# A change to a kernel

A Trainium2 kernel in raw Bass. Each change is traced through the code before it is run; then its result is given, and at the end why.

## The kernel

This version passes the check below. Lines that stand in the diff are not repeated here, as marked.

~~~python
import concourse.bass as bass
# ... lines 2 to 8 stand in the diff
    P = 128
    B, _, KT, T = x.shape
    OT = KT
    G = params.shape[2]
    NA = w1.shape[0]
    NL = la.shape[0]
    R2 = b2n.shape[2]
    R3 = a3.shape[0] // NA
    R = R2 + R3
    D = KT * P
    HALF = KT // 2
# ... lines 20 to 32 stand in the diff
            return ctx.enter_context(nc.sbuf_tensor(name, shape, dt))
        def pb(name):
            return ctx.enter_context(nc.psum_tensor(name, [P, 512], f32))
        def sem(name):
# ... lines 37 to 54 stand in the diff
        negtop = sb("negtop", [P, 8])
        rdelta = sb("rdelta", [P, G])
# ... lines 57 to 64 stand in the diff
        ul0 = sb("ul0", [P, D], f32r)
        va = sb("va", [P, KT, R2])
        vg = sb("vg", [P, KT, R3])
        vh = sb("vh", [P, KT, P], f32r)
        vl = sb("vl", [P, KT, P], f32r)
        lowh = sb("lowh", [P, T], f32r)
        lows = sb("lows", [P, T], f32r)
        b3s = w1b[:, OT - 1, :].rearrange("p (k r) -> p k r", k=KT)
# ... lines 73 to 85 stand in the diff
        small_in = sem("small_in")
        stage_in = [sem(f"stage_in{c}") for c in range(2)]
        u_in = sem("u_in")
# ... lines 89 to 94 stand in the diff
        mask_ready = sem("mask_ready")
        u_ready = sem("u_ready")
        clamped = sem("clamped")
# ... lines 98 to 105 stand in the diff
        vl_ready = sem("vl_ready")
        uh_ready = sem("uh_ready")
        ul_ready = sem("ul_ready")
        low_done = sem("low_done")
        lowh_ready = sem("lowh_ready")
        lows_ready = sem("lows_ready")
        d_done = sem("d_done")
        dmask_ready = sem("dmask_ready")
        g_done = sem("g_done")
        g_ready = sem("g_ready")
        e_done = sem("e_done")
        e_ready = sem("e_ready")
        w2h_ready = sem("w2h_ready")
        w2l_ready = sem("w2l_ready")
        block = ctx.enter_context(nc.Block())
        def chunk(t, c):
# ... lines 122 to 129 stand in the diff
                cut = slice(c * HALF, (c + 1) * HALF)
                sp.dma_start(xin[:, cut, :], x[bass.ds(b, 1), :, cut, :].rearrange("b p k t -> (b p) k t")) \
                    .then_inc(x_in[c], 16)
            def load_w1(a, j):
                sp.dma_start(w1b[:, 2 * j:2 * j + 2, :],
                             w1[bass.ds(a, 1), :, 2 * j:2 * j + 2, :].rearrange("a p j n -> (a p) j n")) \
                    .then_inc(w1_in[j], 16)
            def load_uv(a, lab):
                for r in (0, DUP):
                    sp.dma_start(ua[r:r + R2, :], e_dram[bass.ds(a, 1)].rearrange("a r n -> (a r) n")) \
                        .then_inc(u_in, 16)
                    sp.dma_start(ua[r + R2:r + R, :], a3[bass.ds(a * R3, R3), :]).then_inc(u_in, 16)
                sp.dma_start(va[:, :, :], la[bass.ds(lab, 1)].rearrange("a p k r -> (a p) k r")) \
                    .then_inc(v_in, 16)
                sp.dma_start(vg[:, :, :], g_dram[bass.ds(a, 1)].rearrange("a p k r -> (a p) k r")) \
                    .then_inc(v_in, 16)
            def ids_of(b):
                a = sp.value_load(ids_a[0:1, bass.ds(b, 1)], min_val=0, max_val=NA - 1)
# ... lines 148 to 169 stand in the diff
                else:
# ... lines 171 to 194 stand in the diff
                    load_x(b + 2, 0)
                sp.wait_ge(vl_ready, 4 * (b + 1))
# ... lines 197 to 203 stand in the diff
                    load_x(b + 2, 1)
            with sp.Fori(0, LAST - 1) as b:
# ... lines 206 to 231 stand in the diff
                        act.wait_ge(y_cut, 2 * b + c)
# ... lines 233 to 253 stand in the diff
                nc.scalar.activation(lowh[:, :], low_bank[:, 0:T], ACT.Copy, scale=lscale[:, 0:1]) \
# ... lines 255 to 283 stand in the diff
                if s % G:
                    dve.wait_ge(y_ready, STEPS * b + s)
                    n = MASKS * b + s - s // G
                    dve.wait_ge(clamped, n)
# ... lines 288 to 311 stand in the diff
            def cut_y(b, c):
                dve.wait_ge(y_ready, STEPS * b + G * (c + 1))
                nc.vector.scalar_tensor_tensor(ycut, absx[:, :], top[:, G - 1:G], y[:, :],
# ... lines 315 to 340 stand in the diff
                dve.wait_ge(uh_ready, b + 1)
                nc.vector.tensor_tensor(ul0[0:DUP, :], ua[0:DUP, :], uhh[0:DUP, :].bitcast(f32),
                                        ALU.subtract).then_inc(ul_ready, 1)
            def split_low(b):
                dve.wait_ge(lowh_ready, 2 * (b + 1))
                nc.vector.scalar_tensor_tensor(lows[DUP:P, :], low_bank[DUP:P, 0:T], lscale[DUP:P, 0:1],
# ... lines 347 to 355 stand in the diff
            nc.vector.tensor_scalar(ylow[:, :], par[:, 2, :], -1.0, None, ALU.mult).then_inc(par_step, 1)
            nc.vector.tensor_scalar(yhigh[:, :], par[:, 2, :], -1.0, TOP_LEVEL, ALU.mult, ALU.add) \
                .then_inc(par_step, 1)
            dve.wait_ge(par_step, 4)
# ... lines 360 to 488 stand in the diff
    import concourse.bacc as bacc
    from concourse.bass_utils import run_bass_kernel_spmd
    P = 128
    x = np.asarray(inputs["x"])
    B, T, D = x.shape
    KT = D // P
    w1 = np.asarray(inputs["L1_cond_weight"])
    w2 = np.asarray(inputs["L2_cond_W"])
    la = np.asarray(inputs["L2_cond_lora_A"])
    b2 = np.asarray(inputs["L2_cond_lora_B_w"])
    a3 = np.asarray(inputs["L3_cond_A"])
    b3 = np.asarray(inputs["L3_cond_B"])
    NA, NL, R2, R3 = w1.shape[0], la.shape[0], la.shape[2], a3.shape[2]
    params = np.stack([np.asarray(inputs[n]) for n in
                       ("condB_thresholds", "condB_deltas", "condB_zeropoints")])
    row = np.arange(P)
    arrays = {
        "x": x.reshape(B, T, KT, P).transpose(0, 3, 2, 1),
        "params": np.broadcast_to(params, (P,) + params.shape),
        "w1": w1.reshape(NA, KT, P, KT, P).transpose(0, 4, 1, 3, 2).reshape(NA, P, KT, D),
        "w2t": w2.reshape(KT, P, KT, P).transpose(0, 3, 2, 1).reshape(KT, P, D),
        "w2n": w2.reshape(KT, P, KT, P).transpose(2, 1, 0, 3).reshape(KT, P, D),
        "b3t": b3.reshape(NA * R3, KT, P).transpose(2, 1, 0),
        "b2n": b2.reshape(KT, P, R2).transpose(1, 0, 2),
        "b2r": np.tile(b2.T, (P // R2, 1)),
        "a3": a3.transpose(0, 2, 1).reshape(NA * R3, D),
        "la": la.reshape(NL, KT, P, R2).transpose(0, 2, 1, 3),
# ... lines 516 to 531 stand in the diff
~~~

## The check

Each version is built for the chip and then run in the instruction-level simulator with its race detector on. The run must end, and the outputs must be finite and agree with the reference within bounds. A version can fail by a data race, a semaphore race, a deadlock, NaN or inf, wrong values, a read of memory that it has not written, or a refusal by the build. The simulator fills memory that was never written with NaN and refuses most reads of bytes that still belong to an earlier tile.

## Change 1, to the kernel above

~~~diff
--- before.py
+++ after.py
@@ -2,7 +2,7 @@
 from concourse import mybir
 from contextlib import ExitStack
 def quantised_residual_adapter_stack(nc, x, params, w1, w2t, w2n, b3t, b2n, b2r, a3, la, ids_b, ids_a,
-                                     own_rows, low_scale, out, e_dram, g_dram):
+                                     own_rows, low_scale, ident, out, e_dram, g_dram):
     f32, f32r, bf16, i16 = mybir.dt.float32, mybir.dt.float32r, mybir.dt.bfloat16, mybir.dt.int16
     ALU = mybir.AluOpType
     ACT = mybir.ActivationFunctionType
@@ -20,13 +20,14 @@
     CH = HALF * T
     TOP_LEVEL = 63.0
     MAGIC = 1.5 * 2.0 ** 23
-    BANKS = 4
-    TILES = 2 * OT
+    PAIRS = OT // 2
+    OUT_BANKS = 2
     STEPS = 2 * G
     MASKS = STEPS - 2
     DUP = 64
     EH = NA * R2 // P
     LAST = B - 1
+    TQ, MK = 2, 4
     ctx = ExitStack()
     with ctx:
         def sb(name, shape, dt=f32):
@@ -37,18 +38,18 @@
             return ctx.enter_context(nc.semaphore(name))
         xin = sb("xin", [P, KT, T])
         x1 = sb("x1", [P, KT, T])
-        x2 = sb("x2", [P, KT, T])
+        x2 = sb("x2", [P, 2, 2 * T])
         x2h = sb("x2h", [P, KT, T], f32r)
         x2l = sb("x2l", [P, KT, T], f32r)
-        outb = sb("outb", [P, OT, T])
+        outb = sb("outb", [P, PAIRS, 2 * T])
         w1b = sb("w1b", [P, OT, KT * P])
         w2h = sb("w2h", [P, OT, KT * P], f32r)
         w2l = sb("w2l", [P, OT, KT * P], f32r)
         stage = sb("stage", [P, 2, KT * P])
         absx = sb("absx", [P, CH])
-        tq = sb("tq", [P, 2, CH])
+        tq = sb("tq", [P, TQ, CH])
         uq = sb("uq", [P, 2, CH])
-        mask = sb("mask", [P, 2, CH], bf16)
+        mask = sb("mask", [P, MK, CH], bf16)
         y = sb("y", [P, CH])
         par = sb("par", [P, 3, G])
         top = sb("top", [P, 8])
@@ -57,8 +58,10 @@
         ylow = sb("ylow", [P, G])
         yhigh = sb("yhigh", [P, G])
         magic = sb("magic", [P, 1])
+        top_spare = sb("top_spare", [P, 2])
         lscale = sb("lscale", [P, 1])
         rows = sb("rows", [P, NA])
+        eye = sb("eye", [P, P])
         dmask = sb("dmask", [P, NA, R2])
         ua = sb("ua", [P, D])
         uhh = sb("uhh", [P, D], f32r)
@@ -73,13 +76,13 @@
         b2s = w1b[:, OT - 2, 0:KT * R2].rearrange("p (k r) -> p k r", k=KT)
         ycut = uq[:, 1, :]
         gsb = ua[:, :].rearrange("p (a k r) -> p a k r", a=NA, k=KT)
-        a3s = outb[:, 0:HALF, :].rearrange("p k t -> p (k t)")
-        b2rep = outb[:, HALF:KT, :].rearrange("p k t -> p (k t)")
-        esb = x2[:, :, :].rearrange("p (h k) t -> p h (k t)", h=EH)
-        bank = [pb(f"bank{i}") for i in range(BANKS)]
+        a3s = outb[:, 0:2, :].rearrange("p j t -> p (j t)")
+        b2rep = outb[:, 2:4, :].rearrange("p j t -> p (j t)")
+        esb = x2
+        x2_bank = [pb(f"x2_bank{i}") for i in range(PAIRS)]
+        out_bank = [pb(f"out_bank{i}") for i in range(OUT_BANKS)]
         low_bank = pb("low_bank")
-        g_bank = [pb(f"g_bank{i}") for i in range(2)]
-        e_bank = pb("e_bank")
+        de_bank = pb("de_bank")
         par_in = sem("par_in")
         x_in = [sem(f"x_in{c}") for c in range(2)]
         w1_in = [sem(f"w1_in{j}") for j in range(OT // 2)]
@@ -89,6 +92,7 @@
         v_in = sem("v_in")
         store_done = [sem(f"store_done{c}") for c in range(2)]
         pads = sem("pads")
+        ua_zero = sem("ua_zero")
         par_step = sem("par_step")
         abs_ready = sem("abs_ready")
         t_ready = sem("t_ready")
@@ -98,8 +102,12 @@
         y_ready = sem("y_ready")
         y_cut = sem("y_cut")
         x1_ready = sem("x1_ready")
-        tile_done = sem("tile_done")
-        banks_free = sem("banks_free")
+        pair_done = sem("pair_done")
+        x2_ready = sem("x2_ready")
+        out_ready = sem("out_ready")
+        e_out = [sem(f"e_out{i}") for i in range(2)]
+        eye_in = sem("eye_in")
+        diag_ready = sem("diag_ready")
         x2h_ready = sem("x2h_ready")
         x2l_ready = sem("x2l_ready")
         vh_ready = sem("vh_ready")
@@ -122,8 +130,10 @@
             return t[:, c * HALF:(c + 1) * HALF, :].rearrange("p k t -> p (k t)")
         def group_of(s):
             return G - 1 - s % G
-        def tiles_read(n):
-            return BANKS + n
+        def x2_pairs(n):
+            return PAIRS + n
+        def out_pairs(n):
+            return OUT_BANKS + n
         @block.sync
         def _(sp):
             def load_x(b, c):
@@ -148,22 +158,30 @@
                 lab = sp.value_load(ids_b[0:1, bass.ds(b, 1)], min_val=0, max_val=NL - 1)
                 return a, lab
             def store(b, c):
-                cut = slice(c * HALF, (c + 1) * HALF)
-                sp.dma_start(out[bass.ds(b, 1), :, cut, :].rearrange("b p k t -> (b p) k t"),
-                             outb[:, cut, :]).then_inc(store_done[c], 16)
+                sp.dma_start(out[bass.ds(b, 1), :, 2 * c:2 * c + 2, :].rearrange("b p j t -> (b p) j t"),
+                             outb[:, 2 * c:2 * c + 2, :]).then_inc(store_done[c], 16)
             sp.dma_start(par[:, :, :], params[:, :, :]).then_inc(par_in, 16)
             load_x(0, 0)
+            for dst, src in ((b3s, b3t), (b2s, b2n), (rows[:, :], own_rows), (lscale[:, :], low_scale),
+                             (a3s, a3), (b2rep, b2r)):
+                sp.dma_start(dst, src).then_inc(small_in, 16)
             load_x(0, 1)
-            for dst, src in ((b3s, b3t), (b2s, b2n), (a3s, a3), (b2rep, b2r), (rows[:, :], own_rows),
-                             (lscale[:, :], low_scale)):
-                sp.dma_start(dst, src).then_inc(small_in, 16)
+            sp.dma_start(eye[:, :], ident[:, :]).then_inc(eye_in, 16)
             a0, lab0 = ids_of(0)
+            def store_e(e, done):
+                h, n = divmod(e, 2)
+                sp.wait_ge(e_ready, e + 1)
+                sp.dma_start(e_dram.rearrange("(h a) r n -> h (a r) n", h=EH)[h, :, n * 512:(n + 1) * 512],
+                             esb[:, e % 2, :]).then_inc(done, 16)
             for i in range(KT):
                 if i >= 2:
                     sp.wait_ge(g_done, i - 1)
                 sp.dma_start(stage[:, i % 2, :], w2n[i, :, :]).then_inc(stage_in[i % 2], 16)
-                if i % 2 == 1 and i // 2 < OT // 2 - 1:
+                if i % 2 == 1 and i // 2 < PAIRS - 1:
                     load_w1(a0, i // 2)
+                e = i - (KT - 2 * EH + 1)
+                if e >= 0:
+                    store_e(e, e_out[e % 2])
             for i in range(OT):
                 if i < 2:
                     sp.wait_ge(g_done, KT - 1 + i)
@@ -171,24 +189,25 @@
                     sp.wait_ge(w2l_ready, i - 1)
                 sp.dma_start(stage[:, i % 2, :], w2t[i, :, :]).then_inc(stage_in[i % 2], 16)
                 if i == 1:
-                    sp.wait_ge(g_ready, KT)
-                    load_w1(a0, OT // 2 - 1)
+                    sp.wait_ge(x1_ready, 1)
+                    load_x(1, 0)
+                    sp.wait_ge(g_ready, 2)
                     sp.dma_start(g_dram.rearrange("a p k r -> p a k r"), gsb[:, :, :, :]) \
                         .then_inc(store_done[0], 16)
-                    sp.wait_ge(e_ready, 2 * EH)
-                    sp.dma_start(e_dram.rearrange("(h a) r n -> (a r) h n", h=EH), esb) \
-                        .then_inc(store_done[1], 16)
-            sp.wait_ge(store_done[0], 16)
-            sp.wait_ge(store_done[1], 16)
-            sp.wait_ge(pads, 4)
-            load_uv(a0, lab0)
-            for c in range(2):
-                sp.wait_ge(x1_ready, c + 1)
-                load_x(1, c)
+                    load_w1(a0, PAIRS - 1)
+                    store_e(2 * EH - 1, store_done[1])
+                    sp.wait_ge(store_done[0], 16)
+                    sp.wait_ge(store_done[1], 16)
+                    sp.wait_ge(e_out[0], 32)
+                    sp.wait_ge(e_out[1], 16)
+                    sp.wait_ge(ua_zero, 1)
+                    load_uv(a0, lab0)
+            sp.wait_ge(x1_ready, 2)
+            load_x(1, 1)
             def next_batch(b, ahead):
                 a, lab = ids_of(b + 1)
-                for j in range(OT // 2):
-                    sp.wait_ge(tile_done, TILES * b + 2 * j + 2)
+                for j in range(PAIRS):
+                    sp.wait_ge(pair_done, 2 * PAIRS * b + j + 1)
                     load_w1(a, j)
                 if ahead:
                     sp.wait_ge(x1_ready, 2 * (b + 1) + 1)
@@ -197,7 +216,7 @@
                 sp.wait_ge(ul_ready, b + 1)
                 load_uv(a, lab)
                 for c in range(2):
-                    sp.wait_ge(banks_free, tiles_read(TILES * b + OT + (c + 1) * HALF))
+                    sp.wait_ge(out_ready, out_pairs(PAIRS * b + 2 * c + 2))
                     store(b, c)
                 if ahead:
                     sp.wait_ge(x1_ready, 2 * (b + 1) + 2)
@@ -206,26 +225,39 @@
                 next_batch(b, True)
             next_batch(LAST - 1, False)
             for c in range(2):
-                sp.wait_ge(banks_free, tiles_read(TILES * LAST + OT + (c + 1) * HALF))
+                sp.wait_ge(out_ready, out_pairs(PAIRS * LAST + 2 * c + 2))
                 store(LAST, c)
             for c in range(2):
                 sp.wait_ge(store_done[c], 16 * (B + 1))
         @block.gpsimd
         def _(pool):
+            nc.gpsimd.memset(vh[:, :, :].bitcast(f32), 0.0).then_inc(pads, 1)
+            nc.gpsimd.memset(vl[:, :, :].bitcast(f32), 0.0).then_inc(pads, 1)
+            nc.gpsimd.memset(ul0[:, :].bitcast(f32), 0.0).then_inc(pads, 1)
+            pool.wait_ge(eye_in, 16)
             for o in range(OT):
+                pool.wait_ge(stage_in[o % 2], 16 * (KT // 2 + o // 2 + 1))
+                diag = stage[:, o % 2, o * P:(o + 1) * P]
+                nc.gpsimd.tensor_tensor(diag, diag, eye[:, :], ALU.add).then_inc(diag_ready, 1)
                 pool.wait_ge(w2h_ready, o + 1)
                 nc.gpsimd.tensor_tensor(w2l[:, o, :], stage[:, o % 2, :], w2h[:, o, :].bitcast(f32),
                                         ALU.subtract).then_inc(w2l_ready, 1)
+                if o == 0:
+                    pool.wait_ge(store_done[0], 16)
+                    nc.gpsimd.memset(ua[:, :], 0.0).then_inc(ua_zero, 1)
+        EARLY = 3
+        def at(early, *steps):
+            return [step - (EARLY if early else 0) for step in steps]
         @block.scalar
         def _(act):
-            def quantiser(b, s, first):
+            def quantiser(b, s, first=False):
                 c, g = s // G, group_of(s)
                 n = STEPS * b + s
                 if s % G == 0:
                     act.wait_ge(x_in[c], 16 * (b + 1))
-                if not (first and s < 2):
-                    act.wait_ge(u_ready, n - 1)
-                nc.scalar.activation(tq[:, s % 2, :], chunk(xin, c), ACT.Identity, bias=magic[:, 0:1],
+                if not (first and s < TQ):
+                    act.wait_ge(u_ready, n - TQ + 1)
+                nc.scalar.activation(tq[:, s % TQ, :], chunk(xin, c), ACT.Identity, bias=magic[:, 0:1],
                                      scale=rdelta[:, g:g + 1]).then_inc(t_ready, 1)
                 if s % G == 1:
                     if not (first and c == 0):
@@ -233,21 +265,25 @@
                     nc.scalar.activation(absx[:, :], chunk(xin, c), ACT.Abs).then_inc(abs_ready, 1)
                     act.wait_ge(abs_ready, 2 * b + c + 1)
                 if s % G:
-                    if not (first and s < 3):
-                        act.wait_ge(y_ready, n - 1)
-                    nc.scalar.activation(mask[:, s % 2, :], absx[:, :], ACT.Relu,
+                    if not (first and s < MK):
+                        act.wait_ge(y_ready, n - MK + 1)
+                    nc.scalar.activation(mask[:, s % MK, :], absx[:, :], ACT.Relu,
                                          bias=negtop[:, g:g + 1], scale=1.0).then_inc(mask_ready, 1)
-            def round_x2(b, k):
-                act.wait_ge(banks_free, tiles_read(TILES * b + k + 1))
-                nc.scalar.activation(x2h[:, k, :], x2[:, k, :], ACT.Copy).then_inc(x2h_ready, 1)
-            def round_v(b):
+            def round_x2(b, j):
+                act.wait_ge(x2_ready, x2_pairs(PAIRS * b + j + 1))
+                nc.scalar.activation(x2h[:, 2 * j:2 * j + 2, :].rearrange("p k t -> p (k t)"),
+                                     x2[:, j % 2, :], ACT.Copy).then_inc(x2h_ready, 1)
+            def round_v(b, first):
                 act.wait_ge(v_in, 32 * (b + 1))
-                act.wait_ge(banks_free, tiles_read(TILES * b))
-                for at in (0, DUP):
-                    nc.scalar.activation(vh[:, :, at:at + R2], va[:, :, :], ACT.Copy).then_inc(vh_ready, 1)
-                    nc.scalar.activation(vh[:, :, at + R2:at + R], vg[:, :, :], ACT.Copy).then_inc(vh_ready, 1)
-            def round_u(b):
+                if not first:
+                    act.wait_ge(low_done, b)
+                for c in (0, DUP):
+                    nc.scalar.activation(vh[:, :, c:c + R2], va[:, :, :], ACT.Copy).then_inc(vh_ready, 1)
+                    nc.scalar.activation(vh[:, :, c + R2:c + R], vg[:, :, :], ACT.Copy).then_inc(vh_ready, 1)
+            def round_u(b, first):
                 act.wait_ge(u_in, 64 * (b + 1))
+                if not first:
+                    act.wait_ge(pair_done, 2 * PAIRS * b)
                 nc.scalar.activation(uhh[:, :], ua[:, :], ACT.Copy).then_inc(uh_ready, 1)
             def round_low(b):
                 act.wait_ge(low_done, b + 1)
@@ -255,29 +291,50 @@
                     .then_inc(lowh_ready, 1)
                 nc.scalar.activation(lows[0:DUP, :], low_bank[0:DUP, 0:T], ACT.Copy,
                                      scale=lscale[0:DUP, 0:1]).then_inc(lowh_ready, 1)
+            def finish_out(b, j):
+                if j % 2 == 0:
+                    act.wait_ge(store_done[j // 2], 16 * (b + 1))
+                act.wait_ge(pair_done, 2 * PAIRS * b + PAIRS + j + 1)
+                nc.scalar.activation(outb[:, j, :], out_bank[j % OUT_BANKS][:, :], ACT.Copy) \
+                    .then_inc(out_ready, 1)
+            def round_w2(o):
+                act.wait_ge(diag_ready, o + 1)
+                nc.scalar.activation(w2h[:, o, :], stage[:, o % 2, :], ACT.Copy).then_inc(w2h_ready, 1)
             act.wait_ge(par_step, 7)
-            act.wait_ge(pads, 3)
             for s in range(STEPS):
                 quantiser(0, s, True)
             act.wait_ge(small_in, 96)
-            for o in range(OT):
-                act.wait_ge(stage_in[o % 2], 16 * (KT // 2 + o // 2 + 1))
-                nc.scalar.activation(w2h[:, o, :], stage[:, o % 2, :], ACT.Copy).then_inc(w2h_ready, 1)
-            def batch(b, quantise):
-                for s in range(STEPS):
-                    if s == 2:
-                        round_v(b)
-                    if s == 4:
-                        round_u(b)
-                    if 1 <= s <= KT:
-                        round_x2(b, s - 1)
-                    if s == KT + 1:
+            act.wait_ge(pads, 4)
+            round_w2(0)
+            quantiser(1, 0)
+            round_w2(1)
+            quantiser(1, 1)
+            def batch(b, steps, early=False):
+                v_at, u_at, low_at = at(early, 5, 6, 10)
+                x2_at = at(early, 6, 7, 8, 8)
+                out_at = at(early, 12, 14, 15, 17)
+                for s in range(2, STEPS + 2):
+                    if s < 2 + steps:
+                        quantiser(b + 1 + s // STEPS, s % STEPS)
+                    if early and s < OT:
+                        round_w2(s)
+                    if s == v_at:
+                        round_v(b, early)
+                    if s == u_at:
+                        round_u(b, early)
+                    for j in range(PAIRS):
+                        if s == x2_at[j]:
+                            round_x2(b, j)
+                    if s == low_at:
                         round_low(b)
-                    if quantise:
-                        quantiser(b + 1, s, False)
-            with act.Fori(0, LAST) as b:
-                batch(b, True)
-            batch(LAST, False)
+                    for j in range(PAIRS):
+                        if s == out_at[j]:
+                            finish_out(b, j)
+            batch(0, STEPS, True)
+            with act.Fori(1, LAST - 1) as b:
+                batch(b, STEPS)
+            batch(LAST - 1, STEPS - 2)
+            batch(LAST, 0)
         @block.vector
         def _(dve):
             def await_value(b, s):
@@ -288,24 +345,18 @@
                     dve.wait_ge(mask_ready, n)
             def select(s):
                 if s % G:
-                    nc.vector.copy_predicated(y[:, :], mask[:, s % 2, :].bitcast(i16), uq[:, s % 2, :]) \
+                    nc.vector.copy_predicated(y[:, :], mask[:, s % MK, :].bitcast(i16), uq[:, s % 2, :]) \
                         .then_inc(y_ready, 1)
-            def quantiser(b, s):
+            def value(b, s):
                 g = group_of(s)
-                n = STEPS * b + s
-                dve.wait_ge(t_ready, n + 1)
-                if s % G < 2:
-                    dve.wait_ge(x1_ready, 2 * b + (s - 1) // G if s else 2 * b)
-                if s:
-                    await_value(b, s - 1)
-                nc.vector.tensor_scalar(uq[:, s % 2, :], tq[:, s % 2, :], -MAGIC, par[:, 1, g:g + 1],
+                if s % G == 1:
+                    dve.wait_ge(x1_ready, 2 * b + s // G)
+                dve.wait_ge(t_ready, STEPS * b + s + 1)
+                nc.vector.tensor_scalar(uq[:, s % 2, :], tq[:, s % TQ, :], -MAGIC, par[:, 1, g:g + 1],
                                         ALU.add, ALU.mult).then_inc(u_ready, 1)
-                if s:
-                    select(s - 1)
-                if s == G:
-                    cut_y(b, 0)
-                    dve.wait_ge(y_cut, 2 * b + 1)
-                dve.wait_ge(u_ready, n + 1)
+            def clamp(b, s):
+                g = group_of(s)
+                dve.wait_ge(u_ready, STEPS * b + s + 1)
                 clamped_y = uq[:, s % 2, :] if s % G else y[:, :]
                 nc.vector.tensor_scalar(clamped_y, uq[:, s % 2, :], ylow[:, g:g + 1], yhigh[:, g:g + 1],
                                         ALU.max, ALU.min).then_inc(clamped if s % G else y_ready, 1)
@@ -315,26 +366,44 @@
                                                ALU.is_gt, ALU.mult).then_inc(y_cut, 1)
             def add_y(b, c):
                 dve.wait_ge(y_cut, 2 * b + c + 1)
-                nc.vector.tensor_tensor(chunk(x1, c), chunk(xin, c), ycut, ALU.add) \
-                    .then_inc(x1_ready, 1)
-            def finish_x2(b, k):
-                dve.wait_ge(tile_done, TILES * b + k + 1)
-                nc.vector.tensor_tensor(x2[:, k, :], bank[k % BANKS][:, 0:T], x1[:, k, :], ALU.add) \
-                    .then_inc(banks_free, 1)
-            def split_x2(b, k):
-                dve.wait_ge(x2h_ready, KT * b + k + 1)
-                nc.vector.tensor_tensor(x2l[:, k, :], x2[:, k, :], x2h[:, k, :].bitcast(f32), ALU.subtract) \
-                    .then_inc(x2l_ready, 1)
-            def finish_out(b, o):
-                if o % HALF == 0:
-                    dve.wait_ge(store_done[o // HALF], 16 * (b + 1))
-                dve.wait_ge(tile_done, TILES * b + OT + o + 1)
-                nc.vector.tensor_tensor(outb[:, o, :], bank[o % BANKS][:, 0:T], x2[:, o, :], ALU.add) \
-                    .then_inc(banks_free, 1)
+                nc.vector.tensor_tensor(chunk(x1, c), chunk(xin, c), ycut, ALU.add).then_inc(x1_ready, 1)
+            def quantiser(b, s, first=False, meanwhile=None):
+                before = None if first and s == 0 else (b, s - 1) if s else (b - 1, STEPS - 1)
+                if before:
+                    await_value(*before)
+                value(b, s)
+                if meanwhile:
+                    meanwhile()
+                if before:
+                    select(before[1])
+                    if s % G == 0:
+                        chunk_before = (before[0], before[1] // G)
+                        cut_y(*chunk_before)
+                        add_y(*chunk_before)
+                        dve.wait_ge(y_cut, 2 * chunk_before[0] + chunk_before[1] + 1)
+                clamp(b, s)
+            def flush(b):
+                await_value(b, STEPS - 1)
+                select(STEPS - 1)
+                cut_y(b, 1)
+                add_y(b, 1)
+            def finish_x2(b, j):
+                dve.wait_ge(pair_done, 2 * PAIRS * b + j + 1)
+                if j >= 2:
+                    dve.wait_ge(x2l_ready, PAIRS * b + j - 1)
+                nc.vector.tensor_tensor(x2[:, j % 2, :], x2_bank[j][:, :],
+                                        x1[:, 2 * j:2 * j + 2, :].rearrange("p k t -> p (k t)"), ALU.add) \
+                    .then_inc(x2_ready, 1)
+            def split_x2(b, j):
+                dve.wait_ge(x2h_ready, PAIRS * b + j + 1)
+                pair = slice(2 * j, 2 * j + 2)
+                nc.vector.tensor_tensor(x2l[:, pair, :].rearrange("p k t -> p (k t)"), x2[:, j % 2, :],
+                                        x2h[:, pair, :].rearrange("p k t -> p (k t)").bitcast(f32),
+                                        ALU.subtract).then_inc(x2l_ready, 1)
             def split_v(b):
                 dve.wait_ge(vh_ready, 4 * (b + 1))
-                for at in (0, DUP):
-                    for src, lo, hi in ((va, at, at + R2), (vg, at + R2, at + R)):
+                for c in (0, DUP):
+                    for src, lo, hi in ((va, c, c + R2), (vg, c + R2, c + R)):
                         nc.vector.tensor_tensor(vl[:, :, lo:hi], src[:, :, :], vh[:, :, lo:hi].bitcast(f32),
                                                 ALU.subtract).then_inc(vl_ready, 1)
             def split_u(b):
@@ -347,9 +416,6 @@
                                                lowh[DUP:P, :].bitcast(f32), ALU.mult, ALU.subtract) \
                     .then_inc(lows_ready, 1)
             nc.vector.memset(magic[:, :], MAGIC).then_inc(pads, 1)
-            nc.vector.memset(vh[:, :, :].bitcast(f32), 0.0).then_inc(pads, 1)
-            nc.vector.memset(vl[:, :, :].bitcast(f32), 0.0).then_inc(pads, 1)
-            nc.vector.memset(ul0[:, :].bitcast(f32), 0.0).then_inc(banks_free, BANKS)
             dve.wait_ge(par_in, 16)
             nc.vector.max(top[:, :], par[:, 0, :]).then_inc(par_step, 1)
             nc.vector.reciprocal(rdelta[:, :], par[:, 1, :]).then_inc(par_step, 1)
@@ -360,129 +426,151 @@
             nc.vector.tensor_scalar(negtop[:, :], top[:, :], -1.0, None, ALU.mult).then_inc(par_step, 1)
             nc.vector.tensor_tensor(ylow[:, :], ylow[:, :], par[:, 1, :], ALU.mult).then_inc(par_step, 1)
             nc.vector.tensor_tensor(yhigh[:, :], yhigh[:, :], par[:, 1, :], ALU.mult).then_inc(par_step, 1)
+            nc.vector.memset(top_spare[:, 0:1], 0.0).then_inc(x2_ready, PAIRS)
+            nc.vector.memset(top_spare[:, 1:2], 0.0).then_inc(out_ready, OUT_BANKS)
             dve.wait_ge(par_step, 7)
             def adapters_part(s):
-                if s == 1:
+                if s == 4:
                     dve.wait_ge(d_done, 1)
                     for a in range(NA):
-                        nc.vector.tensor_scalar(dmask[:, a, :], e_bank[:, 0:R2], rows[:, a:a + 1], None,
+                        nc.vector.tensor_scalar(dmask[:, a, :], de_bank[:, 0:R2], rows[:, a:a + 1], None,
                                                 ALU.mult).then_inc(dmask_ready, 1)
-                if 2 <= s < 2 + KT:
-                    i = s - 2
-                    dve.wait_ge(g_done, i + 1)
-                    nc.vector.tensor_tensor(gsb[:, :, i, :],
-                                            g_bank[i % 2][:, 0:NA * R3].rearrange("p (a r) -> p a r", a=NA),
-                                            b3s[:, i, :].rearrange("p (a r) -> p a r", a=NA), ALU.add) \
-                        .then_inc(g_ready, 1)
-                if 2 + KT <= s < 2 + KT + 2 * EH:
-                    h, n = divmod(s - 2 - KT, 2)
-                    cut = slice(n * 512, (n + 1) * 512)
-                    dve.wait_ge(e_done, 2 * h + n + 1)
-                    nc.vector.tensor_tensor(esb[:, h, cut], e_bank[:, :], b2rep[:, cut], ALU.add) \
+                if s in (11, 14):
+                    h = (s - 11) // 3
+                    tiles = slice(h * HALF, (h + 1) * HALF)
+                    dve.wait_ge(g_done, HALF * (h + 1))
+                    for i in range(h * HALF, (h + 1) * HALF):
+                        done = nc.vector.tensor_tensor(
+                            gsb[:, :, i, :],
+                            out_bank[h][:, (i % HALF) * P:(i % HALF + 1) * P].rearrange("p (a r) -> p a r", a=NA),
+                            b3s[:, i, :].rearrange("p (a r) -> p a r", a=NA), ALU.add)
+                    done.then_inc(g_ready, 1)
+                if 6 <= s < 6 + 2 * EH:
+                    e = s - 6
+                    dve.wait_ge(e_done, e + 1)
+                    if e >= 2:
+                        dve.wait_ge(e_out[e % 2], 16)
+                    nc.vector.tensor_tensor(esb[:, e % 2, :], de_bank[:, :],
+                                            b2rep[:, (e % 2) * 512:(e % 2 + 1) * 512], ALU.add) \
                         .then_inc(e_ready, 1)
             for s in range(STEPS):
-                quantiser(0, s)
+                quantiser(0, s, True)
                 adapters_part(s)
-                if s == G:
-                    add_y(0, 0)
-            await_value(0, STEPS - 1)
-            select(STEPS - 1)
-            cut_y(0, 1)
-            add_y(0, 1)
-            for c in range(2):
-                dve.wait_ge(store_done[c], 16)
-            nc.vector.memset(ua[:, :], 0.0).then_inc(pads, 1)
-            def batch(b, quantise):
-                for s in range(STEPS):
-                    if 1 <= s <= KT:
-                        finish_x2(b, s - 1)
-                    if s == KT:
-                        split_x2(b, KT - 1)
-                    if s == 3:
+            quantiser(1, 0)
+            def batch(b, steps, early=False):
+                v_at, u_at, low_at = at(early, 4, 5, 10)
+                finish_at = at(early, 5, 6, 7, 8)
+                for s in range(1, STEPS + 1):
+                    if s == v_at:
                         split_v(b)
-                    if s == 5:
+                    if s == u_at:
                         split_u(b)
-                    if s == KT + 1:
+                    if s == low_at:
                         split_low(b)
-                    if KT < s < STEPS - 1:
-                        finish_out(b, s - KT - 1)
-                    if quantise:
-                        quantiser(b + 1, s)
-                    if quantise and s == KT:
-                        add_y(b + 1, 0)
-                    if 1 <= s < KT:
-                        split_x2(b, s - 1)
-                if quantise:
-                    await_value(b + 1, STEPS - 1)
-                finish_out(b, OT - 2)
-                if quantise:
-                    select(STEPS - 1)
-                    cut_y(b + 1, 1)
-                    add_y(b + 1, 1)
-                finish_out(b, OT - 1)
-            with dve.Fori(0, LAST) as b:
-                batch(b, True)
-            batch(LAST, False)
+                    for j in range(PAIRS):
+                        if s == finish_at[j]:
+                            finish_x2(b, j)
+                    urgent = (lambda: split_x2(b, PAIRS - 1)) if s == finish_at[-1] else None
+                    if s < 1 + steps:
+                        quantiser(b + 1 + s // STEPS, s % STEPS, meanwhile=urgent)
+                    elif urgent:
+                        urgent()
+                    for j in range(PAIRS - 1):
+                        if s == finish_at[j]:
+                            split_x2(b, j)
+            batch(0, STEPS, True)
+            with dve.Fori(1, LAST - 1) as b:
+                batch(b, STEPS)
+            batch(LAST - 1, STEPS - 1)
+            flush(LAST)
+            batch(LAST, 0)
         @block.tensor
         def _(pe):
             pe.wait_ge(small_in, 96)
             for k in range(KT):
-                last = nc.tensor.matmul(e_bank[:, 0:R2], b3s[:, k, :], b2s[:, k, :],
+                last = nc.tensor.matmul(de_bank[:, 0:R2], b3s[:, k, :], b2s[:, k, :],
                                         start=(k == 0), stop=(k == KT - 1))
             last.then_inc(d_done, 1)
+            def adapters_e(e):
+                per = P // R2
+                h, n = divmod(e, 2)
+                if e:
+                    pe.wait_ge(e_ready, e)
+                else:
+                    pe.wait_ge(dmask_ready, NA)
+                nc.tensor.matmul(de_bank[:, :], dmask[:, h * per:(h + 1) * per, :].rearrange("p a r -> p (a r)"),
+                                 a3s[:, n * 512:(n + 1) * 512], start=True, stop=True).then_inc(e_done, 1)
             for i in range(KT):
                 pe.wait_ge(stage_in[i % 2], 16 * (i // 2 + 1))
-                if i >= 2:
-                    pe.wait_ge(g_ready, i - 1)
                 for o in range(OT):
-                    last = nc.tensor.matmul(g_bank[i % 2][:, 0:NA * R3], stage[:, i % 2, o * P:(o + 1) * P],
-                                            b3s[:, o, :], start=(o == 0), stop=(o == OT - 1))
+                    last = nc.tensor.matmul(out_bank[i // HALF][:, (i % HALF) * P:(i % HALF + 1) * P],
+                                            stage[:, i % 2, o * P:(o + 1) * P], b3s[:, o, :],
+                                            start=(o == 0), stop=(o == OT - 1))
                 last.then_inc(g_done, 1)
-            pe.wait_ge(dmask_ready, NA)
-            for h in range(EH):
-                for n in range(2):
-                    if 2 * h + n:
-                        pe.wait_ge(e_ready, 2 * h + n)
-                    per = P // R2
-                    nc.tensor.matmul(e_bank[:, :], dmask[:, h * per:(h + 1) * per, :].rearrange("p a r -> p (a r)"),
-                                     a3s[:, n * 512:(n + 1) * 512], start=True, stop=True).then_inc(e_done, 1)
-            def free_bank(b, s):
-                pe.wait_ge(banks_free, TILES * b + s + 1)
-                return bank[s % BANKS][:, 0:T]
-            def batch(b):
-                for o in range(OT):
-                    if o % 2 == 0:
-                        pe.wait_ge(w1_in[o // 2], 16 * (b + 1))
-                    into = free_bank(b, o)
-                    for k in range(KT):
-                        if o == 0 and k % HALF == 0:
-                            pe.wait_ge(x1_ready, 2 * b + k // HALF + 1)
-                        last = nc.tensor.matmul(into, w1b[:, o, k * P:(k + 1) * P], x1[:, k, :],
-                                                start=(k == 0), stop=(k == KT - 1))
-                    last.then_inc(tile_done, 1)
-                pe.wait_ge(vl_ready, 4 * (b + 1))
-                for k in range(KT):
-                    pe.wait_ge(x2l_ready, KT * b + k + 1)
+                e = i - HALF + 1
+                if 0 <= e < 2 * EH:
+                    adapters_e(e)
+            def product(b, o, tiles):
+                into = out_bank[o // 2 % OUT_BANKS][:, (o % 2) * T:(o % 2 + 1) * T]
+                for k in tiles:
+                    cut = slice(k * P, (k + 1) * P)
+                    for i, (w, xs) in enumerate(((w2h, x2h), (w2l, x2h), (w2h, x2l))):
+                        nc.tensor.matmul(into, w[:, o, cut], xs[:, k, :], start=(o % 2 == 0 and k == 0 and i == 0),
+                                         stop=False, skip_group_check=True)
+            def v_x2(tiles):
+                for k in tiles:
                     for i, (v, xs) in enumerate(((vh, x2h), (vl, x2h), (vh, x2l))):
                         last = nc.tensor.matmul(low_bank[:, 0:T], v[:, k, :], xs[:, k, :],
-                                                start=(k == 0 and i == 0), stop=(k == KT - 1 and i == 2))
-                last.then_inc(low_done, 1)
-                for o in range(OT):
-                    into = free_bank(b, OT + o)
+                                                start=(k == 0 and i == 0), stop=(k == KT - 1 and i == 2),
+                                                skip_group_check=True)
+                return last
+            def batch(b, w2_comes=False):
+                for c in range(2):
+                    pe.wait_ge(x1_ready, 2 * b + c + 1)
+                    for o in range(OT):
+                        j = o // 2
+                        if c == 0 and o % 2 == 0:
+                            pe.wait_ge(w1_in[j], 16 * (b + 1))
+                            pe.wait_ge(x2_ready, PAIRS * b + j + 1)
+                        for k in range(c * HALF, (c + 1) * HALF):
+                            last = nc.tensor.matmul(x2_bank[j][:, (o % 2) * T:(o % 2 + 1) * T],
+                                                    w1b[:, o, k * P:(k + 1) * P], x1[:, k, :],
+                                                    start=(o % 2 == 0 and k == 0), stop=(k == KT - 1),
+                                                    skip_group_check=True)
+                        if c == 1 and o % 2 == 1:
+                            last.then_inc(pair_done, 1)
+                early, late = range(KT - 2), range(KT - 2, KT)
+                pe.wait_ge(vl_ready, 4 * (b + 1))
+                pe.wait_ge(x2l_ready, PAIRS * (b + 1) - 1)
+                v_x2(early)
+                pe.wait_ge(out_ready, PAIRS * b + 1)
+                if w2_comes:
+                    pe.wait_ge(w2l_ready, 1)
+                product(b, 0, early)
+                pe.wait_ge(x2l_ready, PAIRS * (b + 1))
+                v_x2(late).then_inc(low_done, 1)
+                product(b, 0, late)
+                for o in range(1, OT):
                     if o % 2 == 0:
-                        pe.wait_ge(w2l_ready, o + 2)
-                    for k in range(KT):
-                        cut = slice(k * P, (k + 1) * P)
-                        for i, (w, xs) in enumerate(((w2h, x2h), (w2l, x2h), (w2h, x2l))):
-                            nc.tensor.matmul(into, w[:, o, cut], xs[:, k, :], start=(k == 0 and i == 0),
-                                             stop=False)
-                    if o == 0:
-                        pe.wait_ge(lows_ready, b + 1)
-                        pe.wait_ge(ul_ready, b + 1)
-                    cut = slice(o * P, (o + 1) * P)
-                    nc.tensor.matmul(into, uhh[:, cut], lows[:, :], start=False, stop=False)
-                    nc.tensor.matmul(into, ul0[:, cut], lows[:, :], start=False, stop=True).then_inc(tile_done, 1)
-            with pe.Fori(0, B) as b:
+                        pe.wait_ge(out_ready, PAIRS * b + o // 2 + 1)
+                    if w2_comes:
+                        pe.wait_ge(w2l_ready, o + 1)
+                    product(b, o, range(KT))
+                    if o % 2 == 1:
+                        if o == 1:
+                            pe.wait_ge(lows_ready, b + 1)
+                            pe.wait_ge(ul_ready, b + 1)
+                        for q in (o - 1, o):
+                            into = out_bank[o // 2 % OUT_BANKS][:, (q % 2) * T:(q % 2 + 1) * T]
+                            cut = slice(q * P, (q + 1) * P)
+                            nc.tensor.matmul(into, uhh[:, cut], lows[:, :], start=False, stop=False,
+                                             skip_group_check=True)
+                            last = nc.tensor.matmul(into, ul0[:, cut], lows[:, :], start=False, stop=True,
+                                                    skip_group_check=True)
+                        last.then_inc(pair_done, 1)
+            pe.wait_ge(g_ready, 2)
+            batch(0, True)
+            with pe.Fori(1, B) as b:
                 batch(b)
 def kernel(**inputs):
     import numpy as np
@@ -516,16 +604,17 @@
         "ids_b": np.asarray(inputs["itok_B_0_2"]).reshape(1, B),
         "ids_a": np.asarray(inputs["itok_B_3_7"]).reshape(1, B),
         "own_rows": (row[:, None] // R3 == np.arange(NA)).astype(np.float32),
+        "ident": np.eye(P, dtype=np.float32),
         "low_scale": np.where(row % 64 < R2, 0.5, 1.0).astype(np.float32)[:, None],
     }
     arrays = {n: np.ascontiguousarray(a) for n, a in arrays.items()}
     nc = bacc.Bacc("TRN2", target_bir_lowering=False, num_devices=1)
     args = {n: nc.dram_tensor(n, a.shape, mybir.dt.from_np(a.dtype), kind="ExternalInput").ap()
             for n, a in arrays.items()}
-    args["out"] = nc.dram_tensor("out", (B, P, KT, T), mybir.dt.float32, kind="ExternalOutput").ap()
+    args["out"] = nc.dram_tensor("out", (B, P, KT // 2, 2 * T), mybir.dt.float32, kind="ExternalOutput").ap()
     args["e_dram"] = nc.dram_tensor("e_dram", (NA, R2, D), mybir.dt.float32, kind="Internal").ap()
     args["g_dram"] = nc.dram_tensor("g_dram", (NA, P, KT, R3), mybir.dt.float32, kind="Internal").ap()
     quantised_residual_adapter_stack(nc, **args)
     r = run_bass_kernel_spmd(nc, [arrays], core_ids=[0])
-    got = np.asarray(r.results[0]["out"])
+    got = np.asarray(r.results[0]["out"]).reshape(B, P, KT, T)
     return np.ascontiguousarray(got.transpose(0, 3, 2, 1).reshape(B, T, D))
~~~

### Trace

1. The diff in order.
   - A new argument `ident` and constants `PAIRS`, `OUT_BANKS`, `TQ=2`, `MK=4`. `x2` becomes two pair slots, `outb` four pairs, `mask` four slots. New `top_spare` and `eye`; `esb` becomes `x2`.
   - PSUM becomes `x2_bank`, `out_bank`, `low_bank`, `de_bank`. New semaphores: `ua_zero`, `pair_done`, `x2_ready`, `out_ready`, `e_out`, `eye_in`, `diag_ready`.
   - sync: E is stored in four parts, and `load_uv` moves into the stage loop.
   - gpsimd: zero fills, the diagonal add and the `ua` fill.
   - scalar: `round_w2` is interleaved, pairs are rounded, and it drains the output.
   - vector: quantiser rotated by one step. tensor: chunk-outer first product, shared banks, split second product. Host: `ident`, output shape.

2. Shapes. A pair fills a 512-column bank, so T=256. The old `esb` view with D=1024 gives KT=8 and EH=2, the last `e_ready` split being two cuts per h. Eight maxima in `top` and `out_at` reaching 17 fit G=8, so STEPS=16. PSUM: 4+2+1+1 = 8 banks.

3. SBUF. `x2` loses 4096 bytes, `mask` gains 4096, `eye` 512, `top_spare` 8. With KT=8 and R2=32, R3=16, the large buffers sum to 205 KiB = 209920 bytes. The small ones add about 400 bytes, below about 208 KiB. It fits.

4. E path. PE runs `adapters_e(e)` at i=e+3; vector adds at s=6..9; sync stores e=0,1,2 at i=5,6,7 and e=3 at the second loop's i=1. e=2 reuses slot 0: `dve.wait_ge(e_out[e % 2], 16)` needs store 0, issued after `e_ready` 1. Stage 5 was already issued before that store, so PE i=5 can run. e=3 likewise needs store 1. There is no cycle. Totals: `e_out[0]` 32, `e_out[1]` 16, `store_done[1]` 16, as waited.

5. Can `finish_x2(0,0)` overwrite `esb` slot 0 while store 2 still reads it? `load_w1(a0, PAIRS - 1)` precedes the wait for 32, so `pair_done` does not carry that wait. Vector runs `split_v(0)` at early s=1, before finish at s=2. That waits `vh_ready` 4, from `round_v`, from `v_in` 32, from `load_uv`, which sync issues after all E and G waits. Closed by that chain.

6. G path. Four tiles go into one bank at different columns, each with its own start. The Trainium skill's PSUM page says start clears bits, not data, and each group ends before the next, so the sums stand. Vector reads bank h after `g_done` 4 or 8; PE is then in the other bank, in `de_bank` or held at `pe.wait_ge(g_ready, 2)`. Only the last of four adds increments `g_ready`. The Trainium skill calls the vector queue strict FIFO, with a pipeline flush between operations, so the last completion covers the earlier writes. `pe.wait_ge(g_ready, 2)` guards reuse of `out_bank`.

7. `act.wait_ge(pads, 3)` is gone. Who orders `magic`? Its memset precedes all `par_step` increments on vector, and ACT waits for 7, on the same FIFO basis. `vh`, `vl`, `ul0` are covered by `pads` 4 (three pool, one vector) before batch 0.

8. Diagonal. `w2t` column block k=o holds the identity block of output o. Pool waits for `stage_in` 80 at o=0, adds in place; ACT waits `diag_ready`, pool waits `w2h_ready`, and sync refills after `w2l_ready`. G used unmodified `w2n` earlier. The high and low split keeps 1+w, so the residual is carried by the product and the removed add is matched.

9. Startup order. ACT: `round_w2(0)`, `quantiser(1,0)` needing `x_in[0]` 32; sync issues that after `x1_ready` 1. Sync then needs `g_ready` 2, from vector s=14, whose inputs ACT has already made. Pool's `ua` fill needs the G store. Vector finishes `quantiser(1,0)`, including `cut_y(0,1)`, before `split_v`; ACT's `quantiser(1,1)` needs `y_cut` 2, met. ACT `quantiser(1,2)` needs `u_ready` 17, met. No cycle.

10. Quantiser slots. `tq` reuse waits `u_ready >= n-1`, so value n-2 is read. Mask reuse waits `y_ready >= n-3`, so select n-4 is done; 16 divides by 4. At s=8, value 8 goes to `uq` slot 0, select(7) reads slot 1, then `cut_y` fills slot 1 as `ycut`; value 9 waits `x1_ready` 2b+1. `clamp` into `y` waits `y_cut`. Sound.

11. Pair counters. PE x2 pair j waits `x2_ready` 4b+j+1: seed 4 plus the finishes through (b-1,j). Output pair q waits `out_ready` q+1, seed 2 plus finishes through q-2. The seed comes from vector and the rest from ACT; ACT's first needs `pair_done` 5, after PE passed the seed wait, so no rival increment meets it. `pair_done` is 8b+j+1 and 8b+5+j, consistent with ACT, vector and sync.

12. Accumulation. In `x2_bank` and `out_bank` only the even half's first matmul starts; the odd half finds cleared bits and overwrites. c=1 adds. `low_bank` starts once. No second start falls inside an open bank.

13. Middle trip. Vector s=8: `finish_x2(b,3)`, value 8, urgent split waiting for ACT's s=8 `round_x2(3)`. ACT reaches it after `quantiser(b+1,8)`, whose waits are `x_in[1]` and value 6. `add_y(b+1,0)` comes after `pair_done` for all pairs, so PE has left `x1`. `finish_x2` j>=2 waits `x2l_ready` 4b+j-1, freeing its slot. `round_v` waits `low_done` b; `round_u` waits `pair_done` 8b.

14. PE's early part needs pairs 0..2 (`x2l_ready` 4b+3), exactly tiles 0..5. `lows` and `ul_ready` are awaited at o=1.

15. Last trip. The Fori ends at LAST-2, quantising up to (LAST,0) on vector and (LAST,1) on ACT. The next batch runs to step 15, then `flush(LAST)`. `store_done` ends at 16(B+1): one adapter store plus B outputs. Pass.

16. Forecast: pass. The riskiest new access is `finish_x2(0,0)` over the E staging slot, closed by `dve.wait_ge(vh_ready, 4 * (b + 1))`. The remaining doubt is the reliance on FIFO completion for `magic` and `g_ready`.

Verdict before the run: it passes the check (chance of passing: 83 in 100).

### Result

The version passed the check.

## Why change 1 passed

A near version deadlocked:

~~~text
DeadlockException: Deadlock detected!
simulate(): machine quiescent with 56 timeline(s) still parked — deadlock:
  core 0 I-1099: parked on SemWait { wait: SyncWait { sync_type: semaphore, id: 118, ant_name: Some("t_ready"), wait_mode: sem_ge_imm, wait_value: Some(17), wait_reg: None }, receive_overhead_ns: 7 }
  core 0 I-1850: parked on SemWait { wait: SyncWait { sync_type: semaphore, id: 124, ant_name: Some("x1_ready"), wait_mode: sem_ge_imm, wait_value: Some(2), wait_reg: None }, receive_overhead_ns: 29 }
[cut]
~~~

From that version to this one:

~~~diff
--- before.py
+++ after.py
@@ -190,4 +190,6 @@
                 sp.dma_start(stage[:, i % 2, :], w2t[i, :, :]).then_inc(stage_in[i % 2], 16)
                 if i == 1:
+                    sp.wait_ge(x1_ready, 1)
+                    load_x(1, 0)
                     sp.wait_ge(g_ready, 2)
                     sp.dma_start(g_dram.rearrange("a p k r -> p a k r"), gsb[:, :, :, :]) \
@@ -201,6 +203,4 @@
                     sp.wait_ge(ua_zero, 1)
                     load_uv(a0, lab0)
-                    sp.wait_ge(x1_ready, 1)
-                    load_x(1, 0)
             sp.wait_ge(x1_ready, 2)
             load_x(1, 1)
@@ -243,4 +243,7 @@
                 nc.gpsimd.tensor_tensor(w2l[:, o, :], stage[:, o % 2, :], w2h[:, o, :].bitcast(f32),
                                         ALU.subtract).then_inc(w2l_ready, 1)
+                if o == 0:
+                    pool.wait_ge(store_done[0], 16)
+                    nc.gpsimd.memset(ua[:, :], 0.0).then_inc(ua_zero, 1)
         EARLY = 3
         def at(early, *steps):
@@ -455,6 +458,4 @@
                 adapters_part(s)
             quantiser(1, 0)
-            dve.wait_ge(store_done[0], 16)
-            nc.vector.memset(ua[:, :], 0.0).then_inc(ua_zero, 1)
             def batch(b, steps, early=False):
                 v_at, u_at, low_at = at(early, 4, 5, 10)
~~~

The startup order could most easily have broken. On sync, `load_x(1, 0)` now stands right after `sp.wait_ge(x1_ready, 1)`, before `sp.wait_ge(ua_zero, 1)`. `x1_ready` 1 comes from `add_y(0,0)` in vector's `quantiser(0,8)`, which needs nothing from batch 1. Scalar's `quantiser(1, 0)` can then meet `x_in[0]` at 32 and raise `t_ready` to 17. The fill of `ua` sits on gpsimd behind `store_done[0]`, so it does not depend on vector's batch 1 work.

In the near version sync waited for `ua_zero` before it issued that load. Vector zeroed `ua` only after `quantiser(1, 0)`, whose `value(1, 0)` needs `t_ready` 17; scalar could not reach 17 without the load. This closes a cycle: sync, `ua_zero`, vector, `t_ready`, scalar, `x_in[0]`, sync. The message shows a wait parked on `t_ready` 17, and another on `x1_ready` 2, whose increment comes from `add_y(0,1)` later in the same `quantiser(1, 0)`. The `ua_zero` and `x_in` waits are not in the visible part of the message, so those links come from the code. By the code either move alone would cut this cycle; neither was run separately. The deciding rule, from the code and the message, is that a wait holds back every later instruction of its engine's stream.

The trace in hindsight. The forecast was right. Step 9 decided it: it placed the `x` load after `x1_ready` 1, let scalar reach `quantiser(1,0)`, and tied the pool fill to the G store. It did not spell out that sync's `ua_zero` wait now follows the load, which is what the near version got wrong. Step 2's G=8 and step 3's R2=32 and R3=16 were inferred from the code, since the shapes are not printed. Steps 6 and 7 rest on FIFO completion; the skill's warning that the vector flush is no data-visibility fence means the flush adds no proof. The pass settles the startup order in the simulator only; on the chip that reliance is not run.

To carry over. When startup loads and buffer fills move between engines, follow the first next-batch load through every wait ahead of it on its queue, and check that none needs an increment which that load must itself enable.
